# A change to a kernel

A Trainium2 kernel in raw Bass. Each change is traced through the code before it is run; then its result is given, and at the end why.

## The inputs

From the reference program:

~~~python
kernel_name = 'mk_decoder_postln_d2_seqx_r4_89a94b'
~~~

The reference program's inputs, by name, type and shape:

~~~text
x: float32 [8, 256, 512]
ctx_2048: float32 [8, 256, 512]
L0_attn_w_qkv: float32 [1536, 512]
L0_attn_w_out: float32 [512, 512]
L0_xattn_Wq: float32 [512, 512]
L0_xattn_bq: float32 [512]
L0_xattn_Wkv: float32 [512, 1024]
L0_xattn_bkv: float32 [1024]
L0_xattn_Wp: float32 [512, 512]
L0_xattn_bp: float32 [512]
L0_ffn_W0: float32 [2048, 512]
L0_ffn_bias0: float32 [2048]
L0_ffn_W1: float32 [512, 2048]
L0_ffn_bias1: float32 [512]
L1_attn_W_in: float32 [512, 1024]
L1_attn_conv_w: float32 [512, 512, 4]
L1_attn_conv_b: float32 [512]
L1_attn_W_x: float32 [512, 160]
L1_attn_W_dt: float32 [128, 512]
L1_attn_b_dt: float32 [512]
L1_attn_A_log: float32 [512, 16]
L1_attn_D: float32 [512]
L1_attn_W_out: float32 [512, 512]
L1_xattn_Wq: float32 [512, 512]
L1_xattn_Wg: float32 [512, 512]
L1_xattn_bg: float32 [512]
L1_xattn_Wkv: float32 [1024, 512]
L1_xattn_Wo: float32 [512, 512]
L1_ffn_gate: float32 [8, 512]
L1_ffn_expert_bias: float32 [8]
L1_ffn_w1: float32 [8, 256, 512]
L1_ffn_w2: float32 [8, 512, 256]
L1_ffn_w3: float32 [8, 256, 512]
L1_ffn_shared_w1: float32 [256, 512]
L1_ffn_shared_w2: float32 [512, 256]
L1_ffn_shared_w3: float32 [256, 512]
~~~

## The kernel

This version passes the check below. Parts that the changes do not touch are left out, as marked.

~~~python
from contextlib import ExitStack
import concourse.bass as bass
from concourse import mybir
F32 = mybir.dt.float32
F16 = mybir.dt.float16
BF16 = mybir.dt.bfloat16
F32R = mybir.dt.float32r
I32 = mybir.dt.int32
I16 = mybir.dt.int16
U8 = mybir.dt.uint8
ALU = mybir.AluOpType
ACT = mybir.ActivationFunctionType
AX = mybir.AxisListType
P = 128
B, S, D = 8, 256, 512
T = B * S
TT = T // P
TB = S // P
KD = D // P
H, HD = 16, 32
HQ = P // HD
EPS = 1e-5
SCALE = 1.0 / float(HD) ** 0.5
ROUND = 12582912.0
LN255 = 5.541263545158426
# ... lines 26 to 31 stand in the diff
    def __call__(self, ins):
        self.n += 1
        ins.then_inc(self.sem, 1)
        self.eng.wait_ge(self.sem, ONE + self.turn * self.per + self.n)
# ... lines 36 to 39 left out
        ins = v.bn_stats(ln.stats[:, t, :], y[:, t, :])
# ... lines 41 to 43 left out
def normalise_seen(v, chain, y, out, ln, n):
    for t in range(TB):
        ins = v.bn_aggr(ln.moments[:, t, :], ln.stats[:, t, :])
    chain(ins)
    v.tensor_scalar(ln.shifted[:, :], ln.moments[:, :, 1], EPS, None, ALU.add).then_inc(ln.shifted_ready, 1)
    v.wait_ge(ln.rstd_ready, ONE + n + 1)
    for t in range(TB):
        ins = v.tensor_scalar(out[:, t, :], y[:, t, :], ln.moments[:, t, 0:1], ln.rstd[:, t:t + 1],
                              ALU.subtract, ALU.mult)
    return ins
def inverse_root(g, ln, n):
    g.wait_ge(ln.shifted_ready, ONE + n + 1)
    g.tensor_tensor(ln.rstd[:, :], ln.shifted[:, :], ln.minus_half[:, :], ALU.pow).then_inc(ln.rstd_ready, 1)
# ... lines 57 to 59 left out
        self.moments = p.sb("moments", [P, TB, 2])
        self.shifted = p.sb("shifted", [P, TB])
        self.rstd = p.sb("rstd", [P, TB])
# ... lines 63 to 67 left out
def flat(a):
    return a.rearrange("p a b -> p (a b)")
# ... lines 70 to 78 left out
def to_features(pe, dst, w, at, xT, tiles=KD):
# ... lines 80 to 84 left out
def to_tokens(pe, dst, xT, w, at=0, width=D, tiles=KD, first=True, last=True):
# ... lines 86 to 92 left out
def inverse_roots(g, ln, count=B):
# ... lines 94 to 106 left out
def both_stored(stored, count):
    def wait(eng):
        for s in (0, 1):
            eng.wait_ge(stored[s], ONE + 16 * count)
# ... lines 111 to 122 left out
    def sb(self, name, shape, dt=F32):
        return self.stack.enter_context(self.nc.sbuf_tensor(f"{self.name}_{name}", shape, dt, side=self.side))
    def sb_scratch(self, name, shape, dt=F32):
        return self.scratch.enter_context(self.nc.sbuf_tensor(f"{self.name}_{name}", shape, dt, side=self.side))
    def ps(self, name, shape, dt=F32):
        return self.stack.enter_context(self.nc.psum_tensor(f"{self.name}_{name}", shape, dt))
    def sem(self, name, start=ONE):
        self.sems.append(self.nc.alloc_semaphore(name=f"{self.name}_{name}"))
        if start:
            self.nc.gpsimd.sem_inc(self.sems[-1], start)
        return self.sems[-1]
# ... lines 134 to 139 left out
        for sem in self.sems:
# ... lines 141 to 143 left out
def tokens(dram, b):
    return dram.rearrange("(b t p) d -> p b t d", p=P, t=TB)[:, bass.ds(b, 1), :, :].rearrange("p b t d -> p (b t) d")
# ... lines 146 to 150 left out
def self_attention(nc, A, x_in, x_out, hold):
    K, V, Y, Q = range(4)
    TURNS = 3 * KD + TB
    with Phase(nc, "sa", "left") as p:
        y_out = p.sb("y_out", [P, TB, D])
        y = p.sb("y", [P, TB, D])
        ln = Norm(p)
        consts = p.sem("consts"); mask_loaded = p.sem("mask_loaded"); w_loaded = [p.sem(f"w_{name}_loaded") for name in "qkv"]; wo_loaded = p.sem("wo_loaded")
        x_loaded = p.sem("x_loaded"); res_loaded = p.sem("res_loaded"); stored = p.sem("stored")
        wide_full = [p.sem(f"wide_full{i}") for i in (0, 1)]; wide_free = [p.sem(f"wide_free{i}") for i in (0, 1)]
        sc_ps = p.sem("sc_ps"); sc_read = p.sem("sc_read")
        neg_ready = p.sem("neg_ready"); prob_ready = p.sem("prob_ready"); normed = p.sem("normed")
# ... lines 163 to 169 stand in the diff
            v.wait_ge(ln.stats_seen, ONE + 2 * n)
            v.sem_inc(v_waited, 1)
            for t in range(TB):
                ins = v.bn_aggr(ln.moments[:, t, :], ln.stats[:, t, :])
            ins.then_inc(chain_y, 1)
            v.wait_ge(chain_y, ONE + n)
            v.tensor_scalar(ln.shifted[:, :], ln.moments[:, :, 1], EPS, None, ALU.add).then_inc(ln.shifted_ready, 1)
            v.wait_ge(ln.rstd_ready, ONE + n)
            v.wait_ge(stored, ONE + 16 * (n - 1))
            for t in range(TB):
                ins = v.tensor_scalar(y_out[:, t, :], y[:, t, :], ln.moments[:, t, 0:1], ln.rstd[:, t:t + 1],
# ... lines 181 to 187 left out
        def late_sync(sp):
            sp.wait_ge(y_done, ONE + B)
            sp.dma_start(tokens(x_out, B - 1), y_out[:, :, :]).then_inc(stored, 16)
# ... lines 191 to 194 left out
        ident = p.sb("ident", [P, P])
# ... lines 196 to 202 left out
        prob = [p.sb(f"prob{j}", [P, HQ, 3 * P]) for j in range(KD)]
        probT = [p.sb(f"probT{i}", [P, HQ, P]) for i in range(3)]
        top = p.sb("top", [P, HQ, 2])
        neg = [p.sb(f"neg{s}", [P, HQ, 2]) for s in (0, 1)]
# ... lines 207 to 214 stand in the diff
        tp = p.ps("tp", [P, HQ, P])
        block = p.block()
        def run(eng, step):
# ... lines 218 to 241 left out
        def _(sp):
            sp.dma_start(ident[:, :], A["ident"]).then_inc(consts, 16)
            sp.dma_start(x[:, :, :], tokens(x_in, 0)).then_inc(x_loaded, 16)
# ... lines 245 to 248 left out
            def step(n, s, post, back, after, later):
                if post:
                    sp.wait_ge(y_done, ONE + n - 1)
                    sp.dma_start(y[:, :, :], tokens(x_in, n - 1)).then_inc(res_loaded, 16)
                if later and not (isinstance(n, int) and n + 3 >= B):
                    sp.wait_ge(tp_ps, ONE + turn(n, 1, 3) + 1)
                    sp.dma_start(x[:, :, :], tokens(x_in, n + 3)).then_inc(x_loaded, 16)
                if post and not (isinstance(n, int) and n == B):
                    sp.wait_ge(y_done, ONE + n)
                    sp.dma_start(tokens(x_out, n - 1), y_out[:, :, :]).then_inc(stored, 16)
                if isinstance(n, int) and n == B - 3:
                    ahead.fetch_values(sp)
                if isinstance(n, int) and n == B - 2:
                    ahead.fetch(sp)
                    sp.wait_ge(stored, ONE + 32)
                    ahead.fetch_inputs(sp)
            run(sp, step)
# ... lines 266 to 282 stand in the diff
            def step(n, s, post, back, after, later):
                def scores(n, s, j):
                    pe.wait_ge(sc_read, ONE + n * KD + j)
                    if j == 0:
                        pe.wait_ge(wide_free[1], ONE + uses(n - 1, K) + 1)
                    for at, q_at, k_at, width in ((0, 0, 0, P), (P, P, 0, S)):
                        for r in range(HQ):
                            rows = slice(r * HD, (r + 1) * HD)
                            ins = pe.matmul(sc[:, r, at:at + width], q[s][rows, j, q_at:q_at + P],
                                            k[s][rows, j, k_at:k_at + width], start=True, stop=True,
                                            tile_position=(r * HD, 0))
                    ins.then_inc(sc_ps, 1)
                def turned(j, i, src):
                    pe.wait_ge(tp_sb, ONE + turn(n, j, i))
                    for r in range(HQ):
                        ins = pe.transpose(tp[:, r, :], src(r), ident[:, :])
# ... lines 299 to 303 left out
                def values(j):
# ... lines 305 to 308 left out
                    for to, t, part, start, stop in ((0, 0, 0, True, True), (1, 0, 1, True, False), (1, 1, 2, False, True)):
                        for r in range(HQ):
                            rows = slice(r * HD, (r + 1) * HD)
# ... lines 312 to 351 left out
                for j, use in enumerate((K, V, Y, Q)):
# ... lines 353 to 375 left out
                    if j < TB:
                        if later:
                            if j == 0:
                                pe.wait_ge(x_loaded, ONE + 16 * (n + 3))
# ... lines 380 to 386 left out
        def _(act):
# ... lines 388 to 397 left out
            def step(n, s, post, back, after, later):
                def keep(use, i):
# ... lines 400 to 405 left out
                    act.activation(out, src, ACT.Copy).then_inc(wide_free[i], 1)
# ... lines 407 to 415 left out
                for j, use in enumerate((K, V, Y, Q)):
# ... lines 417 to 428 left out
                    if back:
# ... lines 430 to 432 left out
                        act.activation(oT[s][:, j, :], oT_psum[:, :], ACT.Copy).then_inc(oT_sb, 1)
# ... lines 434 to 508 left out
def cross_projections(nc, A, x_in, keep):
    MOVES = 1 + TB * H // 8
    with Phase(nc, "xp", "right") as p:
# ... lines 512 to 522 left out
        x_loaded = [p.sem(f"x_loaded{s}") for s in (0, 1)]
# ... lines 524 to 533 left out
        def fetch(sp):
            sp.dma_start(keep.ident[:, :], A["ident"]).then_inc(consts, 16)
# ... lines 536 to 538 left out
        def fetch_values(sp):
            sp.dma_start(b_v[:, :], A["L0_xattn_bkv"][D:2 * D].rearrange("(k p) -> p k", p=P),
                         allow_slow_non_contiguous=True).then_inc(b_v_loaded, 16)
# ... lines 542 to 544 left out
        def load_x(sp, n, s):
            sp.dma_start(x[s][:, :, :], tokens(x_in, n)).then_inc(x_loaded[s], 16)
        def load_c(sp, n, s):
            sp.dma_start(cT[s][:, :, :], tiled(A["ctxT"])[:, :, bass.ds(n * S, S)]).then_inc(c_loaded[s], 16)
# ... lines 549 to 607 left out
        def _(pe):
# ... lines 609 to 632 left out
            def step(n, s, has_move):
# ... lines 634 to 642 left out
                pe.wait_ge(x_loaded[s], ONE + (n - s) * 8 + 16)
# ... lines 644 to 671 left out
            for i in range(B):
# ... lines 673 to 676 left out
                for t in range(TB):
                    for m in range(KD):
                        at = (i * TB + t) * P
# ... lines 680 to 683 left out
        def _(act):
            act.wait_ge(consts, ONE + 48)
            act.activation(keep.ident_b[:, :], keep.ident[:, :], ACT.Copy).then_inc(ident_b_ready, 1)
# ... lines 687 to 699 left out
            def step(n, s, has_move):
# ... lines 701 to 705 left out
                act.activation(flat(xT[:, :, :]), flat(wide[0][:, :, :]), ACT.Copy).then_inc(xT_sb, 1)
# ... lines 707 to 717 left out
        def _(v):
# ... lines 719 to 721 left out
            def step(n, s, has_move):
# ... lines 723 to 741 left out
                into, at = (vT[0], n * S) if static else (vT[1], (n - B // 2) * S)
# ... lines 743 to 758 left out
            def quarter(i, m):
                at = i % 2 * 2 * S
# ... lines 761 to 801 left out
def cross_heads(nc, keep):
    with Phase(nc, "xh", "left") as p:
# ... lines 804 to 812 left out
        waited = p.sem("waited"); v_ready = p.sem("v_ready")
        loaded = [p.sem(f"loaded{s}") for s in range(SLOTS)]; sp_waited = p.sem("sp_waited")
        def load(sp, h, s):
            for a in range(3):
                rows = slice(a * HD, (a + 1) * HD)
# ... lines 818 to 878 left out
        def _(pe):
# ... lines 880 to 884 left out
            def score_to_see(h, s, t, k, fresh=False):
                out, at, n = look(t, k)
# ... lines 887 to 1020 left out
def cross_output(nc, A, x_in, x_out, keep):
    with Phase(nc, "xo", "right") as p:
        y_out = [p.sb(f"y_out{s}", [P, TB, D]) for s in (0, 1)]
        ln = Norm(p)
# ... lines 1025 to 1029 left out
        x_loaded = [p.sem(f"x_loaded{s}") for s in (0, 1)]
        stored = [p.sem(f"stored{s}") for s in (0, 1)]
# ... lines 1032 to 1161 left out
def gelu_ffn(nc, A, x_in, x_out, hold):
# ... lines 1163 to 1166 left out
    with Phase(nc, "gf", "left") as p:
        hold.conv_at = (nc.sbuf_base + 31) // 32 * 32
        w0 = [p.sb(f"w0_{i}", [P, KD, F], F32R) for i in (0, 1)]
        w1 = [[p.sb(f"w1_first{i}", [P, KF // 2, D], F32R) for i in (0, 1)]]
        y_out = p.sb("y_out", [P, 2, TB, D])
        ln = Norm(p)
        b0 = p.sb("b0", [P, KF])
        b1 = p.sb("b1", [P, D])
        ident = p.sb("ident", [P, P])
# ... lines 1176 to 1181 left out
        x_loaded = [p.sem(f"x_loaded{s}") for s in (0, 1)]
        x_free = [p.sem(f"x_free{s}") for s in (0, 1)]
        stored = [p.sem(f"stored{s}") for s in (0, 1)]
        xT_ps = p.sem("xT_ps"); xT_half = p.sem("xT_half"); xT_sb = p.sem("xT_sb")
        hid_ps = p.sem("hid_ps"); hid_half = p.sem("hid_half"); hid_sb = p.sem("hid_sb")
        y_ps = p.sem("y_ps"); y_read = p.sem("y_read"); y_done = p.sem("y_done"); chain_v = p.sem("chain_v")
        chunks = [(A["W0T"], c) for c in range(KD)] + [(A["W1T"], c) for c in range(KD)]
# ... lines 1189 to 1192 left out
        def fetch(sp):
            sp.dma_start(ident[:, :], A["ident"]).then_inc(consts, 16)
            sp.dma_start(b1[:, :], over_partitions(A["L0_ffn_bias1"], D)).then_inc(consts, 16)
            sp.dma_start(b0[:, :], A["L0_ffn_bias0"].rearrange("(k p) -> p k", p=P),
                         allow_slow_non_contiguous=True).then_inc(consts, 16)
# ... lines 1198 to 1220 left out
        p.fetch, p.fetch_inputs, p.fetch_chunk, p.chunks = fetch, fetch_inputs, fetch_chunk, len(chunks)
# ... lines 1222 to 1241 left out
        p.sb("unused", [P, TB, D], F16)
# ... lines 1243 to 1387 left out
SUMMED = P + HQ
def state_space(nc, A, x_in, x_out, hold):
# ... lines 1390 to 1400 left out
    with Phase(nc, "ss", "right") as p:
# ... lines 1402 to 1404 left out
        ln = Norm(p)
        w_x = p.sb("w_x", [P, KD, DT + 2 * N])
        ident = p.sb("ident", [P, P])
# ... lines 1408 to 1415 left out
        x_loaded = p.sem("x_loaded"); res_loaded = p.sem("res_loaded"); stored = p.sem("stored")
# ... lines 1417 to 1424 left out
        def fetch(sp):
            sp.dma_start(ident[:, :], A["ident"]).then_inc(consts, 16)
            sp.dma_start(w_in[:, :, :], tiled(A["L1_attn_W_in"])).then_inc(w_loaded, 16)
            for tile, name in ((b_conv, "L1_attn_conv_b"), (b_dt, "L1_attn_b_dt"), (skip, "L1_attn_D")):
                sp.dma_start(tile[:, :], A[name].rearrange("(k p) -> p k", p=P),
                             allow_slow_non_contiguous=True).then_inc(consts, 16)
# ... lines 1431 to 1469 left out
        xs = [p.sb(f"xs{s}", [P, KD, S]) for s in (0, 1)]
# ... lines 1471 to 1482 left out
        hold.kv = [flat(a[:, :, :])[:, 0:KD * SUMMED] for a in (delta[0], du[0])]
# ... lines 1484 to 1508 left out
        def place(s, j):
# ... lines 1510 to 1568 left out
        def _(pe):
            pe.wait_ge(consts, ONE + 80)
            pe.wait_ge(w_loaded, ONE + 16)
            def step(q, s, post, back, mid, front):
# ... lines 1573 to 1616 left out
                def piece(k):
# ... lines 1618 to 1729 left out
                    else:
                        if front:
                            wait_read(pe, q, s, XC1)
                            if static and n == -2:
                                pe.wait_ge(padded, ONE + 1)
# ... lines 1735 to 1763 left out
                def results(t):
# ... lines 1765 to 1811 left out
        def _(act):
            act.wait_ge(consts, ONE + 80)
            act.activation(flat(a[:, :, :]), flat(a[:, :, :]), ACT.Exp).then_inc(a_exp, 1)
            def step(q, s, post, back, mid, front):
                n = q * 2 + s
                static = isinstance(q, int)
                def decays(q, s, k):
                    c = chunk_of(q, s, k)
                    if k == 0:
                        act.wait_ge(delta_ready, ONE + q * 2 + s + 1)
                        if isinstance(q, int) and q * 2 + s == 0:
                            act.wait_ge(a_ready, ONE + 1)
                            act.wait_ge(padded, ONE + 1)
# ... lines 1825 to 1836 left out
                def copy(out, src, j):
                    act.activation(out, src, ACT.Copy).then_inc(freed[place(s, j)], 1)
# ... lines 1839 to 1843 left out
                def early_keep(b, j, last_j):
                    at = (KD - 1) * SUMMED
                    copy(hold.kv[b][:, 0:at], wait_filled(act, q, s, j)[:, 0:at], j)
                    copy(hold.kv[b][:, at:], wait_filled(act, q, s, last_j)[:, 0:SUMMED], last_j)
                def early_features(t, j):
                    src = wait_filled(act, q, s, j)
                    act.activation(early_exp[:, t, :], src[:, :], ACT.Relu, scale=-1.0)
                    act.activation(early_relu[:, t, :], src[:, :], ACT.Relu).then_inc(freed[place(s, j)], 1)
                    wait_read(act, q, s, j)
                    act.activation(early_exp[:, t, :], early_exp[:, t, :], ACT.Exp, scale=-1.0).then_inc(keys_ready, 1)
                for k in range(N):
                    if k == 2 and mid:
# ... lines 1856 to 1861 left out
                        convolved(src, (0, 1)).then_inc(freed[place(1 - s, CONV_A)], 1)
                    if k == 6:
                        if mid:
                            convolved(wait_filled(act, q, s, CONV_B), (2, 3)).then_inc(freed[place(s, CONV_B)], 1)
# ... lines 1866 to 1909 left out
                    if k == 10 and mid:
                        for i in (0, 1):
# ... lines 1912 to 1918 left out
                            ins.then_inc(freed[place(s, Z + i)], 1)
                        wait_read(act, q, s, Z + 1)
                        act.activation(flat(soft[:, :, :]), flat(soft[:, :, :]), ACT.Exp, scale=-1.0).then_inc(exp_z, 1)
                        act.wait_ge(exp_z, ONE + n + 2)
                        act.activation(flat(soft[:, :, :]), flat(soft[:, :, :]), ACT.Ln, bias=1.0).then_inc(ln_z, 1)
# ... lines 1924 to 1940 left out
                    if k == 14 and mid:
                        for t in range(TB):
                            src = wait_filled(act, q, s, GATE + t)
                            act.activation(gate[1 - s][:, t, :], src[:, :], ACT.Silu).then_inc(freed[place(s, GATE + t)], 1)
# ... lines 1945 to 1993 left out
        def _(v):
# ... lines 1995 to 1999 left out
            ins.then_inc(padded, 1)
            v.wait_ge(a_exp, ONE + 1)
            v.tensor_scalar(flat(a[:, :, :]), flat(a[:, :, :]), -1.0, None, ALU.mult).then_inc(a_ready, 1)
            def step(q, s, post, back, mid, front):
                n = q * 2 + s
                static = isinstance(q, int)
                def scan(k):
# ... lines 2007 to 2009 left out
                    v.tensor_tensor_scan(flat(state[k % RING][:, :, :]), flat(decay[k % RING][:, :, :]),
                                         flat(state[k % RING][:, :, :]), 0.0, ALU.mult, ALU.add).then_inc(scanned, 1)
# ... lines 2012 to 2021 left out
                for k in range(N):
# ... lines 2023 to 2029 left out
                    if k in (8, 10) and post:
# ... lines 2031 to 2034 left out
                        v.tensor_tensor(y[:, t, :], src[:, :], y[:, t, :], ALU.add).then_inc(freed[place(s, j)], 1)
# ... lines 2036 to 2050 left out
def linear_attention(nc, A, x_in, x_out, hold):
    SMALL = 1e-6
    with Phase(nc, "la", "left") as p:
        assert (nc.sbuf_base + 31) // 32 * 32 == hold.conv_at
        p.sb("under_w_conv", [P, KD * KD * D])
        ln = Norm(p)
        ident = p.sb("ident", [P, P])
        mask = p.sb("mask", [P, SUMMED])
        consts = p.sem("consts"); w_loaded = p.sem("w_loaded"); kv_loaded = p.sem("kv_loaded"); ones_set = p.sem("ones_set")
        x_loaded = [p.sem(f"x_loaded{s}") for s in (0, 1)]
        c_loaded = [p.sem(f"c_loaded{s}") for s in (0, 1)]
        x_free = [p.sem(f"x_free{s}") for s in (0, 1)]
        stored = [p.sem(f"stored{s}") for s in (0, 1)]
# ... lines 2064 to 2068 left out
        oT_ps = p.sem("oT_ps"); oT_sb = p.sem("oT_sb"); y_ps = p.sem("y_ps"); y_read = p.sem("y_read"); y_done = p.sem("y_done")
# ... lines 2070 to 2079 left out
        def load_c(sp, n, s):
            sp.dma_start(cT[s][:, :, :], tiled(A["ctxT"])[:, :, bass.ds(n * S, S)]).then_inc(c_loaded[s], 16)
        def load_x(sp, n, s):
            sp.dma_start(x[s][:, :, :], tokens(x_in, n)).then_inc(x_loaded[s], 16)
        def fetch(sp):
            sp.dma_start(ident[:, :], A["ident"]).then_inc(consts, 16)
# ... lines 2086 to 2094 left out
        def late_vector(v):
            last = Chain(v, chain_y, 3, B - 1)
            last.n = 1
            normalise(v, last, y, y_out[1], ln, B - 1).then_inc(y_done, 1)
# ... lines 2099 to 2101 left out
        def late_sync(sp):
            sp.wait_ge(y_done, ONE + B)
            sp.dma_start(tokens(x_out, B - 1), y_out[1][:, :, :]).then_inc(stored[1], 16)
# ... lines 2105 to 2110 left out
        y_out = [p.sb(f"y_out{s}", [P, TB, D]) for s in (0, 1)]
# ... lines 2112 to 2134 left out
        def _(sp):
# ... lines 2136 to 2150 left out
            for n in range(B - 1):
# ... lines 2152 to 2154 left out
                if n == B - 2:
                    ahead.fetch(sp)
                    for s in (0, 1):
                        sp.wait_ge(stored[s], ONE + 16)
                    ahead.fetch_inputs(sp)
                sp.wait_ge(y_done, ONE + n + 1)
                sp.dma_start(tokens(x_out, n), y_out[n % 2][:, :, :]).then_inc(stored[n % 2], 16)
# ... lines 2162 to 2168 left out
        def _(pe):
            pe.wait_ge(consts, ONE + 64)
            pe.wait_ge(ones_set, ONE + 1)
            def step(n, s, has_y, back, keys):
                if keys:
# ... lines 2174 to 2177 left out
                    to_tokens(pe, w[1], cT[s], w_kv, at=D).then_inc(v_ps, 1)
                if isinstance(n, int) and n == 0:
                    pe.wait_ge(w_loaded, ONE + 48)
                if has_y:
                    pe.wait_ge(o_sb, ONE + n)
                    transpose_tokens(pe, as_features(w[2]), o, ident).then_inc(oT_ps, 1)
                if back:
                    pe.wait_ge(x_loaded[s], ONE + (n - s) * 8 + 16)
# ... lines 2186 to 2188 left out
                    transpose_tokens(pe, as_features(w[0]), x[s], ident).then_inc(xT_ps, 1)
                if has_y:
                    pe.wait_ge(oT_sb, ONE + n)
                    to_tokens(pe, w[2], oT, w_o).then_inc(y_ps, 1)
# ... lines 2193 to 2218 left out
        def _(act):
            def step(n, s, has_y, back, keys):
                if keys:
# ... lines 2222 to 2224 left out
                    act.activation(val[:, :, 0:P], flat(w[1][:, :, :]).rearrange("p (k d) -> p k d", d=P),
                                   ACT.Copy).then_inc(v_sb, 1)
                if has_y:
                    act.wait_ge(oT_ps, ONE + n)
                    act.activation(flat(oT[:, :, :]), flat(w[2][:, :, :]), ACT.Copy).then_inc(oT_sb, 1)
                if back:
                    act.wait_ge(xT_ps, ONE + n + 1)
                    act.activation(flat(xT[:, :, :]), flat(w[0][:, :, :]), ACT.Copy).then_inc(xT_sb, 1)
# ... lines 2233 to 2235 left out
                    act.activation(flat(g[:, :, :]), flat(g[:, :, :]), ACT.Tanh, scale=0.5).then_inc(g_sb, 1)
# ... lines 2237 to 2239 left out
        def _(v):
# ... lines 2241 to 2243 left out
            def step(n, s, has_y, back, keys):
                chain = Chain(v, chain_v, 3, n)
                def feature_map(turn, at, ps_ready, src, dst, ready):
                    v.wait_ge(ps_ready, ONE + at + 1)
                    v.tensor_scalar(low[:, :], flat(src[:, :, :]), 0.0, None, ALU.min).then_inc(low_ready, 1)
# ... lines 2249 to 2251 left out
                    v.wait_ge(ready, ONE + at + 1)
                if keys:
                    feature_map(n * 2 - EARLY, n - EARLY, k_ps, w[0], k, k_sb)
                if has_y:
                    last = Chain(v, chain_y, 3, n - 1)
                    v.wait_ge(y_ps, ONE + n)
# ... lines 2258 to 2260 left out
                    v.wait_ge(stored[1 - s], ONE + (n - 1 - (1 - s)) * 8)
                    if back:
                        normalise(v, last, y, y_out[1 - s], ln, n - 1).then_inc(y_done, 1)
                        last.end()
                if back:
# ... lines 2266 to 2290 left out
                                          each_head(by_heads[:, :, KD - 1, :], TB), ALU.mult))
                    v.wait_ge(g_sb, ONE + n + 1)
                    v.scalar_tensor_tensor(flat(o[:, :, :]), flat(g[:, :, :]), 1.0, flat(o[:, :, :]),
# ... lines 2294 to 2300 stand in the diff
    REGION = T
# ... lines 2302 to 2308 stand in the diff
    U32 = mybir.dt.uint32
    with Phase(nc, "ex", "right") as p:
        ln = Norm(p)
        w1 = p.sb("w1", [P, E * KD, HID], BF16)
        w3 = p.sb("w3", [P, E * KD, HID], BF16)
        w2 = p.sb("w2", [P, E * KH, D], BF16)
# ... lines 2315 to 2317 left out
        router = p.sb("router", [P, KD, E])
        bias = p.sb("bias", [P, E])
        order = p.sb("order", [P, E])
        ident = p.sb("ident", [P, P])
        below = p.sb("below", [P, P])
# ... lines 2323 to 2338 stand in the diff
            sp.dma_start(x[n % SLOTS_X][:, :, :], tokens(x_in, n)).then_inc(x_loaded[n % SLOTS_X], 16)
        def fetch_experts(g):
            for tile, name in ((w1, "w1T"), (w3, "w3T"), (w2, "w2T")):
                g.dma_start(tile[:, :, :], tiled(A[name])).then_inc(e_loaded, 16)
        def fetch(sp):
            sp.dma_start(ident[:, :], A["ident"]).then_inc(consts, 16)
            sp.dma_start(order[:, :], A["order"]).then_inc(consts, 16)
            sp.dma_start(bias[:, :], over_partitions(A["L1_ffn_expert_bias"], E)).then_inc(consts, 16)
# ... lines 2347 to 2355 left out
        x += [p.sb(f"x{s}", [P, TB, D]) for s in range(2, SLOTS_X)]
# ... lines 2357 to 2359 left out
        one = p.sb("one", [P, E])
        base = p.sb("base", [P, E])
        numbers = p.sb("numbers", [P, BLOCKS])
        score = [p.sb(f"score{s}", [P, TB, E]) for s in (0, 1)]
        left = p.sb("left", [P, TB, E])
        same = p.sb("same", [P, TB, E])
        best = p.sb("best", [P, TB])
        pick = p.sb("pick", [P, B, 2, TB, E])
        both = p.sb("both", [P, B, TB, E], BF16)
        before = p.sb("before", [P, TT + 1, E], BF16)
        rank = p.sb("rank", [P, TB, E])
        part = p.sb("part", [P, 2, TB, E])
# ... lines 2372 to 2379 stand in the diff
        past = p.sb("past", [P, BLOCKS, E])
        expert = p.sb("expert", [P, BLOCKS])
        skipped = p.sb("skipped", [P, BLOCKS])
        digits = p.sb("digits", [P, WORDS, PER_WORD])
        powers = p.sb("powers", [P, WORDS, PER_WORD])
        word = p.sb("word", [P, WORDS])
        rows_at = p.sb("rows_at", [P, BLOCKS], I32)
        experts_at = p.sb("experts_at", [P, WORDS], I32)
# ... lines 2388 to 2402 stand in the diff
        xin = [p.ps(f"xin{i}", [P, D]) for i in range(TB)]
        logits, counts = y_psum[:, 0, 0:TB * E], y_psum[:, 0, 0:E]
# ... lines 2405 to 2411 stand in the diff
        @block.sync
        def _(sp):
            behind.late_sync(sp)
            behind.finish(sp)
            for n in range(2, B):
                if n >= SLOTS_X:
                    sp.wait_ge(xT_ps, ONE + n - SLOTS_X + 1)
                    sp.wait_ge(xs_ready, ONE + n - SLOTS_X + 1)
                load_x(sp, n)
            sp.wait_ge(tab_ready, ONE + 1)
            def load_rows(j):
# ... lines 2423 to 2473 stand in the diff
            g.wait_ge(e_loaded, 48)
        @block.tensor
        def _(pe):
            pe.wait_ge(consts, ONE + 80)
            def turn_input(n):
                pe.wait_ge(x_loaded[n % SLOTS_X], ONE + 16 * (n // SLOTS_X + 1))
                pe.wait_ge(xT_sb, ONE + n)
                for t, bank in enumerate(xin):
                    for c in range(KD):
                        ins = pe.transpose(bank[:, c * P:(c + 1) * P], x[n % SLOTS_X][:, t, c * P:(c + 1) * P], ident[:, :])
                ins.then_inc(xT_ps, 1)
            def route(n):
                pe.wait_ge(xT_sb, ONE + n + 1)
                pe.wait_ge(r_exp, ONE + n)
                for t in range(TB):
                    for c in range(KD):
                        ins = pe.matmul(logits[:, t * E:(t + 1) * E], xT[n][:, c, t * P:(t + 1) * P],
                                        router[:, c, :], start=(c == 0), stop=(c == KD - 1))
                ins.then_inc(r_ps, 1)
            def count_earlier(n):
# ... lines 2494 to 2498 left out
                for t in range(TB):
                    out = ranks[n == B - 1][:, t * E:(t + 1) * E]
# ... lines 2501 to 2508 left out
            def load_experts():
                pe.wait_ge(tab_ready, ONE + 1)
                return [pe.value_load(experts_at[0:1, i:i + 1], min_val=0, max_val=E ** PER_WORD - 1) for i in range(WORDS)]
# ... lines 2512 to 2518 stand in the diff
                        .rearrange("p e k n -> p (e k) n")
                    ins = to_features(pe, dst, by_expert, 0, rowT[j % 4], KH)
                ins.then_inc(up_ps, 1)
            def contract(j, e):
# ... lines 2523 to 2525 left out
                by_expert = w2[:, :, :].rearrange("p (e k) n -> p e k n", e=E)[:, bass.ds(e, 1), :, :]\
# ... lines 2527 to 2532 left out
            def add_shared(n):
                if n == 0:
                    pe.wait_ge(oe_ready, ONE + BLOCKS)
                elif n < PAIRS:
                    pe.wait_ge(hid_ready, ONE + B + BLOCKS)
                else:
                    pe.wait_ge(y_done, ONE + n - PAIRS + 1)
                for t in range(TB):
                    out = sums[n % PAIRS][t]
                    for c in range(KD):
                        pe.matmul(out[:, c * P:(c + 1) * P], xT[n][:, c, t * P:(t + 1) * P], ident[:, :],
                                  is_transpose=True, start=(c == 0), stop=False, skip_group_check=True)
                    for k in range(KH):
# ... lines 2546 to 2552 stand in the diff
                                        stop=(i == 1), skip_group_check=True)
                ins.then_inc(y_ps, 1)
            for n in (0, 1):
# ... lines 2556 to 2590 left out
            for n in range(B):
                add_results(n)
                if n >= 1 and n + PAIRS - 1 < B:
                    add_shared(n + PAIRS - 1)
        @block.scalar
        def _(act):
            act.wait_ge(consts, ONE + 80)
            def front(n):
                act.wait_ge(xT_ps, ONE + n + 1)
                for t, bank in enumerate(xin):
                    ins = act.activation(xT[n][:, :, t * P:(t + 1) * P], bank[:, :].rearrange("p (a c) -> p a c", c=P),
                                         ACT.Copy)
                ins.then_inc(xT_sb, 1)
            def odds(n):
                act.wait_ge(r_ps, ONE + n + 1)
                if n >= 2:
                    act.wait_ge(placed, ONE + n - 1)
                act.activation(flat(score[n % 2][:, :, :]), logits, ACT.Exp, scale=-1.0).then_inc(r_exp, 1)
# ... lines 2609 to 2618 stand in the diff
                act.wait_ge(up_ps, ONE + n + 1)
                if n >= 2:
                    act.wait_ge(hid_ready, ONE + n - 1)
                act.activation(flat(shared1[n % 2][:, :, :]), flat(up1[n % 2][:, :, :]), ACT.Silu).then_inc(act_ready, 1)
            def gate(j):
# ... lines 2624 to 2626 left out
                act.activation(flat(act1[j % 2][:, :, :]), flat(up1[j % 2][:, :, :]), ACT.Silu).then_inc(act_ready, 1)
# ... lines 2628 to 2650 left out
        def _(v):
# ... lines 2652 to 2662 left out
            v.tensor_scalar(base[:, :], order[:, :], -float(REGION), float(E * REGION), ALU.mult, ALU.add).then_inc(made, 1)
# ... lines 2664 to 2731 left out
            def take(j):
                v.wait_ge(down, ONE + j + 1)
                if j >= 3:
                    v.wait_ge(oe_sent[j % 3], 16 * TB * (j // 3))
                v.tensor_copy(oe[j % 3][:, :, :], y_psum[:, :, :]).then_inc(oe_ready, 1)
            def normal(n):
                chain = Chain(v, chain_y, 2, n)
                v.wait_ge(y_ps, ONE + n + 1)
                for t in range(TB):
                    ins = v.bn_stats(ln.stats[:, t, :], sums[n % PAIRS][t])
                chain(ins)
                for t in range(TB):
# ... lines 2744 to 2754 stand in the diff
            choose(0)
            behind.late_vector(v)
            choose(1)
            multiply_shared(0)
# ... lines 2759 to 2772 left out
            for j in range(BLOCKS):
# ... lines 2774 to 2776 left out
            take(BLOCKS - 1)
            for n in range(B):
                normal(n)
def decoder(nc, A, out):
    keep, hold = Phase(nc, "xa", "right"), Phase(nc, "hold", "right")
    keep.ident = keep.sb("ident", [P, P])
    keep.ident_b = keep.sb("ident_b", [P, P], BF16)
    keep.q_scale = keep.sb("q_scale", [P, TT, H])
    keep.v_scale = keep.sb("v_scale", [P, KD])
    keep.qT = nc.dram_tensor("xa_qT", [D, T], BF16, kind="Internal").ap()
    keep.kT = nc.dram_tensor("xa_kT", [H, 3 * HD, T], BF16, kind="Internal").ap()
# ... lines 2788 to 2799 stand in the diff
            phases[i - 2].zero()
        if i == 4:
            keep.close()
# ... lines 2803 to 2808 left out
    hold.close()
    nc.all_engine_barrier()
    for p in phases[-2:] + [hold]:
# ... lines 2812 to 2841 left out
def kernel(**inputs):
# ... lines 2843 to 2847 left out
    A = {k[3:]: nc.dram_tensor(k, a.shape, mybir.dt.from_np(a.dtype), kind="ExternalInput").ap()
# ... lines 2849 to 2851 left out
    result = run_bass_kernel_spmd(nc, [arrays], core_ids=[0])
    return result.results[0]["out"].reshape(B, S, D)
~~~

## The check

Each version is built for the chip and then run in the instruction-level simulator with its race detector on. The run must end, and the outputs must be finite and agree with the reference within bounds. A version can fail by a data race, a semaphore race, a deadlock, NaN or inf, wrong values, a read of memory that it has not written, or a refusal by the build. The simulator fills memory that was never written with NaN and refuses most reads of bytes that still belong to an earlier tile.

## Change 1, to the kernel above

~~~diff
--- before.py
+++ after.py
@@ -26,6 +26,8 @@
 NEG = -1e30
 ONE = 1
 EXPERT_ROWS = (8 + 1) * T
+UNUSED = 8
+ROW = 512 + 32
 class Chain:
     def __init__(self, eng, sem, per=0, turn=0):
         self.eng, self.sem, self.per, self.turn, self.n = eng, sem, per, turn, 0
@@ -163,7 +165,7 @@
         tp_ps = p.sem("tp_ps"); tp_sb = p.sem("tp_sb")
         oT_ps = p.sem("oT_ps"); oT_sb = p.sem("oT_sb"); y_done = p.sem("y_done")
         chain_s = p.sem("chain_s"); chain_n = p.sem("chain_n"); chain_y = p.sem("chain_y"); v_waited = p.sem("v_waited")
-        zeros_set = p.sem("zeros_set")
+        unused_set = p.sem("unused_set")
         def finish(eng):
             eng.wait_ge(stored, ONE + 16 * B)
         def shifted(v, n):
@@ -207,8 +209,7 @@
         total = [p.sb(f"total{s}", [P, HQ, 2]) for s in (0, 1)]
         inv = p.sb("inv", [P, HQ, 2])
         oT = [p.sb(f"oT{s}", [P, KD, S]) for s in (0, 1)]
-        zeros = p.sb("zeros", [P, 4096], BF16)
-        unused = p.sb("unused", [P, EXPERT_ROWS // P], mybir.dt.int32)
+        unused = p.sb("unused", [P, UNUSED, ROW], BF16)
         oT_psum = p.ps("oT_psum", [P, S])
         wide = [p.ps(f"wide{i}", [P, D]) for i in (0, 1)]
         sc = p.ps("sc", [P, HQ, D])
@@ -266,17 +267,18 @@
         @block.gpsimd
         def _(g):
             g.memset(ln.minus_half[:, :], -0.5).then_inc(ln.half_set, 1)
-            g.memset(zeros[:, :], 0.0).then_inc(zeros_set, 1)
-            g.iota(unused[:, :], [[1, unused.shape[-1]]], base=2 * T, channel_multiplier=unused.shape[-1]).then_inc(zeros_set, 1)
+            g.memset(unused[:, :, :], 0.0).then_inc(unused_set, 1)
             g.wait_ge(ln.half_set, ONE + 1)
-            g.wait_ge(zeros_set, ONE + 2)
-            g.dma_start(hold.names_in.rearrange("(p r) o -> p (r o)", p=P), unused[:, :].bitcast(hold.names_in.dtype)).then_inc(hold.zeroed, 16)
-            chunks = hold.rows_in.rearrange("(p r) d -> p (r d)", p=P).rearrange("p (c n) -> p c n", n=zeros.shape[-1])
+            g.wait_ge(unused_set, ONE + 1)
+            g.iota(unused[:, :, D:D + 2].bitcast(mybir.dt.int32)[:, :, 0], [[1, UNUSED]], base=2 * T, channel_multiplier=UNUSED)\
+                .then_inc(unused_set, 1)
+            g.wait_ge(unused_set, ONE + 2)
+            chunks = hold.rows_in.rearrange("(p r) d -> p (r d)", p=P).rearrange("p (c n) -> p c n", n=UNUSED * ROW)
             for n in range(B - 1):
                 inverse_root(g, ln, n)
                 for c in range(3 * n, min(3 * n + 3, chunks.shape[1])):
-                    g.dma_start(chunks[:, c, :], zeros[:, :]).then_inc(hold.zeroed, 16)
-            g.wait_ge(hold.zeroed, 16 * (chunks.shape[1] + 1))
+                    g.dma_start(chunks[:, c, :], flat(unused[:, :, :])).then_inc(hold.zeroed, 16)
+            g.wait_ge(hold.zeroed, 16 * chunks.shape[1])
         @block.tensor
         def _(pe):
             pe.wait_ge(consts, ONE + 16)
@@ -2294,7 +2296,7 @@
                                            ALU.add, ALU.mult).then_inc(o_sb, 1)
                     chain.end()
             steps(v, step)
-def experts(nc, A, x_in, x_out, rows_in, names_in):
+def experts(nc, A, x_in, x_out, rows_in):
     E = 8
     HID = 256
     KH = HID // P
@@ -2302,7 +2304,7 @@
     BLOCKS = 2 * T // S + E - 1
     SLOTS_X = 5
     PAIRS = 4
-    NAMES = 4
+    NAME = slice(D, D + 2)
     PER_WORD = 8
     WORDS = -(-BLOCKS // PER_WORD)
     I32 = mybir.dt.int32
@@ -2323,16 +2325,16 @@
         x = [p.sb(f"x{s}", [P, TB, D]) for s in (0, 1)]
         consts = p.sem("consts"); s_loaded = p.sem("s_loaded"); e_loaded = p.sem("e_loaded", start=0)
         x_loaded = [p.sem(f"x_loaded{s}") for s in range(SLOTS_X)]
-        stored = [p.sem(f"stored{s}") for s in (0, 1)]
+        stored = p.sem("stored")
         made = p.sem("made"); xT_ps = p.sem("xT_ps"); xT_sb = p.sem("xT_sb"); r_ps = p.sem("r_ps"); r_exp = p.sem("r_exp")
         chosen = p.sem("chosen"); cum_ps = p.sem("cum_ps"); placed = p.sem("placed"); xs_ready = p.sem("xs_ready")
         scattered = [p.sem(f"scattered{s}", start=0) for s in (0, 1)]
         count_ps = p.sem("count_ps"); tab_ready = p.sem("tab_ready")
-        row_loaded = [p.sem(f"row_loaded{i}") for i in range(4)]
+        block_loaded = [p.sem(f"block_loaded{i}") for i in range(4)]
         up_ps = p.sem("up_ps"); act_ready = p.sem("act_ready"); hid_ready = p.sem("hid_ready"); down = p.sem("down")
-        name_loaded = [p.sem(f"name_loaded{i}") for i in range(NAMES)]; named = p.sem("named")
+        padded = p.sem("padded"); named = p.sem("named")
         oe_ready = p.sem("oe_ready"); oe_sent = [p.sem(f"oe_sent{i}", start=0) for i in range(3)]
-        got = [p.sem(f"got{i}") for i in range(PAIRS)]
+        got = [p.sem(f"got{n}") for n in range(B)]
         y_ps = p.sem("y_ps"); y_done = p.sem("y_done")
         chain_c = p.sem("chain_c"); chain_r = p.sem("chain_r"); chain_p = p.sem("chain_p"); chain_t = p.sem("chain_t"); chain_y = p.sem("chain_y")
         def load_x(sp, n):
@@ -2372,8 +2374,7 @@
         weight = [p.sb(f"weight{s}", [P, 2, TB]) for s in (0, 1)]
         place_f = p.sb("place_f", [P, B, 2, TB])
         place = p.sb("place", [P, B, 2, TB], U32)
-        names = p.sb("names", [P, B, 2, TB], U32)
-        name = [p.sb(f"name{i}", [P, TB], U32) for i in range(NAMES)]
+        name = p.sb("name", [P, BLOCKS, TB, 2], BF16)
         blocks = p.sb("blocks", [P, E])
         blocks_i = p.sb("blocks_i", [P, E], I32)
         ends = p.sb("ends", [P, E])
@@ -2388,15 +2389,16 @@
         xT = [p.sb(f"xT{n}", [P, KD, S]) for n in range(B)]
         shared1 = [p.sb(f"shared1_{i}", [P, KH, S]) for i in (0, 1)]
         shared = [p.sb(f"shared{n}", [P, KH, S]) for n in range(B)]
-        xs = [p.sb(f"xs{s}", [P, 2, TB, D], BF16) for s in (0, 1)]
+        xs = [p.sb(f"xs{s}", [P, 2, TB, ROW], BF16) for s in (0, 1)]
         rowT = [p.sb(f"rowT{i}", [P, KD, S], BF16) for i in range(4)]
         act1 = [p.sb(f"act1_{i}", [P, KH, S], BF16) for i in (0, 1)]
         hid = [p.sb(f"hid{i}", [P, KH, S], BF16) for i in (0, 1)]
         oe = [p.sb(f"oe{i}", [P, TB, D], BF16) for i in range(3)]
         result = [flat(t[:, :, :]).bitcast(BF16).rearrange("p (t n) -> p t n", t=TB) for t in x]
-        result += [t[:, :, :, :].rearrange("p i t d -> p (i t d)").rearrange("p (t n) -> p t n", t=TB) for t in xs]
+        result += [t[:, :, :, :].rearrange("p i t d -> p (i t d)")[:, 0:2 * TB * D].rearrange("p (t n) -> p t n", t=TB)
+                   for t in xs]
         result.append(p.sb("result7", [P, TB, 2 * D], BF16)[:, :, :])
-        y_out = [p.sb(f"y_out{s}", [P, TB, D]) for s in (0, 1)]
+        y_out = [t.rearrange("p t n -> p (t n)").bitcast(ident.dtype).rearrange("p (t d) -> p t d", t=TB) for t in result]
         y_psum = p.ps("y_psum", [P, TB, D])
         up1 = [p.ps(f"up1_{i}", [P, KH, S]) for i in (0, 1)]
         up3 = [p.ps(f"up3_{i}", [P, KH, S]) for i in (0, 1)]
@@ -2405,7 +2407,7 @@
         ranks = [y_psum[:, 1, 0:TB * E], xin[1][:, 0:TB * E]]
         sums = [[y_psum[:, 0, :], y_psum[:, 1, :]]] + [[flat(u[i][:, :, :]) for i in (0, 1)] for u in (up1, up3)]
         sums.append([bank[:, :] for bank in xin])
-        results = nc.dram_tensor("ex_results", [2 * T + (E + 1) * REGION, D], BF16, kind="Internal").ap()
+        results = nc.dram_tensor("ex_results", [2 * T + UNUSED * P, D], BF16, kind="Internal").ap()
         block = p.block()
         def block_rows(dram, at):
             return dram[bass.ds(at, S), :].rearrange("(t p) d -> p t d", p=P)
@@ -2423,51 +2425,49 @@
                 at = sp.value_load(rows_at[0:1, j:j + 1], min_val=0, max_val=EXPERT_ROWS - S)
                 if j == 0:
                     for s in (0, 1):
-                        sp.wait_ge(scattered[s], 16 * 4 * TB * B // 2)
+                        sp.wait_ge(scattered[s], 16 * 2 * TB * B // 2)
                 if j >= 4:
                     sp.wait_ge(up_ps, ONE + B + j - 3)
-                sp.dma_start_transpose(rowT[j % 4][:, :, :], rows_in[bass.ds(at, S), :]).then_inc(row_loaded[j % 4], 16)
-                if j >= NAMES:
-                    sp.wait_ge(oe_sent[(j - NAMES) % 3], 16 * TB * ((j - NAMES) // 3 + 1))
-                sp.dma_start(name[j % NAMES][:, :], names_in[bass.ds(at, S), :].rearrange("(t p) o -> p (t o)", p=P),
-                             allow_slow_non_contiguous=True).then_inc(name_loaded[j % NAMES], 16)
+                rows = rows_in[bass.ds(at, S), :]
+                sp.dma_start(name[:, j, :, :], rows[:, NAME].rearrange("(t p) o -> p t o", p=P),
+                             allow_slow_non_contiguous=True).then_inc(block_loaded[j % 4], 16)
+                sp.dma_start_transpose(rowT[j % 4][:, :, :], rows[:, 0:D]).then_inc(block_loaded[j % 4], 16)
             for j in range(BLOCKS):
                 load_rows(j)
             for i in range(3):
                 sp.wait_ge(oe_sent[i], 16 * TB * ((BLOCKS - 1 - i) // 3 + 1))
             for n in range(B):
-                if n >= PAIRS:
-                    sp.wait_ge(y_ps, ONE + n - PAIRS + 1)
                 sp.dma_start(result[n], results[n * 2 * S:(n + 1) * 2 * S, :]
-                             .rearrange("(t p c) d -> p t (c d)", p=P, c=2)).then_inc(got[n % PAIRS], 16)
+                             .rearrange("(t p c) d -> p t (c d)", p=P, c=2)).then_inc(got[n], 16)
             for n in range(B):
                 sp.wait_ge(y_done, ONE + n + 1)
-                sp.dma_start(tokens(x_out, n), y_out[n % 2][:, :, :]).then_inc(stored[n % 2], 16)
-            for s in (0, 1):
-                sp.wait_ge(stored[s], ONE + 16 * (B // 2))
+                sp.dma_start(tokens(x_out, n), y_out[n][:, :, :]).then_inc(stored, 16)
+            sp.wait_ge(stored, ONE + 16 * B)
         @block.gpsimd
         def _(g):
             behind.late_pool(g)
             g.memset(ln.minus_half[:, :], -0.5).then_inc(ln.half_set, 1)
-            g.iota(names[:, :, :, :].bitcast(I32), [[2 * S, B], [1, 2], [2 * P, TB]], base=0, channel_multiplier=2).then_inc(named, 1)
+            for s in (0, 1):
+                g.memset(xs[s][:, :, :, D:ROW], 0.0).then_inc(padded, 1)
             g.wait_ge(ln.half_set, ONE + 1)
-            g.wait_ge(named, ONE + 1)
+            g.wait_ge(padded, ONE + 2)
             for n in range(B):
+                if n >= 2:
+                    g.wait_ge(scattered[n % 2], 16 * 2 * TB * (n // 2))
+                g.iota(xs[n % 2][:, :, :, NAME].bitcast(I32)[:, :, :, 0], [[1, 2], [2 * P, TB]], base=2 * S * n,
+                       channel_multiplier=2).then_inc(named, 1)
+                g.wait_ge(named, ONE + n + 1)
                 g.wait_ge(placed, ONE + n + 1)
                 g.wait_ge(xs_ready, ONE + n + 1)
                 for i in (0, 1):
                     for t in range(TB):
                         g.indirect_dma_start(rows_in, bass.IndirectOffsetOnAxis(ap=place[:, n, i, t:t + 1], axis=0),
                                              xs[n % 2][:, i, t, :], None).then_inc(scattered[n % 2], 16)
-                for i in (0, 1):
-                    for t in range(TB):
-                        g.indirect_dma_start(names_in, bass.IndirectOffsetOnAxis(ap=place[:, n, i, t:t + 1], axis=0),
-                                             names[:, n, i, t:t + 1], None).then_inc(scattered[n % 2], 16)
             for j in range(BLOCKS):
-                g.wait_ge(name_loaded[j % NAMES], ONE + 16 * (j // NAMES + 1))
+                g.wait_ge(block_loaded[j % 4], ONE + 32 * (j // 4 + 1))
                 g.wait_ge(oe_ready, ONE + j + 1)
                 for t in range(TB):
-                    g.indirect_dma_start(results, bass.IndirectOffsetOnAxis(ap=name[j % NAMES][:, t:t + 1], axis=0),
+                    g.indirect_dma_start(results, bass.IndirectOffsetOnAxis(ap=name[:, j, t, :].bitcast(U32), axis=0),
                                          oe[j % 3][:, t, :], None).then_inc(oe_sent[j % 3], 16)
             for n in range(B):
                 inverse_root(g, ln, n)
@@ -2512,7 +2512,7 @@
             def expert(j):
                 return pe.snap((words[j // PER_WORD] >> (3 * (j % PER_WORD))) & (E - 1), min_val=0, max_val=E - 1)
             def expand(j, e):
-                pe.wait_ge(row_loaded[j % 4], ONE + 16 * (j // 4 + 1))
+                pe.wait_ge(block_loaded[j % 4], ONE + 32 * (j // 4 + 1))
                 pe.wait_ge(hid_ready, ONE + B + j - 1)
                 for dst, w in ((up1[j % 2], w1), (up3[j % 2], w3)):
                     by_expert = w[:, :, :].rearrange("p (e k) n -> p e k n", e=E)[:, bass.ds(e, 1), :, :]\
@@ -2546,7 +2546,7 @@
                         pe.matmul(out, shared[n][:, k, t * P:(t + 1) * P], s2[:, k, :], start=False, stop=False,
                                   skip_group_check=True)
             def add_results(n):
-                pe.wait_ge(got[n % PAIRS], ONE + 16 * (n // PAIRS + 1))
+                pe.wait_ge(got[n], ONE + 16)
                 for t in range(TB):
                     for i in (0, 1):
                         ins = pe.matmul(sums[n % PAIRS][t], ident_b[:, :], result[n][:, t, i * D:(i + 1) * D], start=False,
@@ -2609,10 +2609,10 @@
             def scale(n):
                 act.wait_ge(placed, ONE + n + 1)
                 if n >= 2:
-                    act.wait_ge(scattered[n % 2], 16 * 4 * TB * (n // 2))
+                    act.wait_ge(scattered[n % 2], 16 * 2 * TB * (n // 2))
                 for i in (0, 1):
                     for t in range(TB):
-                        ins = act.activation(xs[n % 2][:, i, t, :], x[n % SLOTS_X][:, t, :], ACT.Copy,
+                        ins = act.activation(xs[n % 2][:, i, t, 0:D], x[n % SLOTS_X][:, t, :], ACT.Copy,
                                              scale=weight[n % 2][:, i, t:t + 1])
                 ins.then_inc(xs_ready, 1)
             def gate_shared(n):
@@ -2744,11 +2744,9 @@
                     ins = v.bn_aggr(ln.moments[:, t, :], ln.stats[:, t, :])
                 chain(ins)
                 v.tensor_scalar(ln.shifted[:, :], ln.moments[:, :, 1], EPS, None, ALU.add).then_inc(ln.shifted_ready, 1)
-                if n >= 2:
-                    v.wait_ge(stored[n % 2], ONE + 16 * (n // 2))
                 v.wait_ge(ln.rstd_ready, ONE + n + 1)
                 for t in range(TB):
-                    ins = v.tensor_scalar(y_out[n % 2][:, t, :], sums[n % PAIRS][t], ln.moments[:, t, 0:1], ln.rstd[:, t:t + 1],
+                    ins = v.tensor_scalar(y_out[n][:, t, :], sums[n % PAIRS][t], ln.moments[:, t, 0:1], ln.rstd[:, t:t + 1],
                                           ALU.subtract, ALU.mult)
                 ins.then_inc(y_done, 1)
                 chain.end()
@@ -2788,12 +2786,11 @@
     after = [nc.dram_tensor(f"x_after_{name}", [T, D], F32, kind="Internal").ap()
              for name in ("self_attention", "cross_attention", "gelu_ffn", "state_space", "linear_attention")]
     hold.zeroed = hold.sem("zeroed", start=0)
-    hold.rows_in = nc.dram_tensor("ex_rows_in", [EXPERT_ROWS, D], BF16, kind="Internal").ap()
-    hold.names_in = nc.dram_tensor("ex_names_in", [EXPERT_ROWS, 1], mybir.dt.uint32, kind="Internal").ap()
+    hold.rows_in = nc.dram_tensor("ex_rows_in", [EXPERT_ROWS, ROW], BF16, kind="Internal").ap()
     stages = [self_attention(nc, A, A["x"], after[0], hold), cross_projections(nc, A, after[0], keep), cross_heads(nc, keep),
               cross_output(nc, A, after[0], after[1], keep), gelu_ffn(nc, A, after[1], after[2], hold),
               state_space(nc, A, after[2], after[3], hold), linear_attention(nc, A, after[3], after[4], hold),
-              experts(nc, A, after[4], out, hold.rows_in, hold.names_in)]
+              experts(nc, A, after[4], out, hold.rows_in)]
     phases = [next(stages[0])]
     for i, stage in enumerate(stages):
         if i >= 2:
~~~

### Trace

1. The diff, in order.
- Constants: `UNUSED = 8`, `ROW = 544`.
- self_attention: `zeros` and the int32 `unused` become one `unused` [P, 8, 544] BF16, `zeros_set` becomes `unused_set`, and the pool fills it and sends chunks of 4352 elements to `rows_in`.
- experts: `names_in` goes, `NAME` is columns 512:514, and `stored` becomes one semaphore. `row_loaded` and `name_loaded` merge into `block_loaded`, `padded` is new, and `got` has eight.
- Tiles: `names` is dropped, `name` is [P, 23, 2, 2], `xs` rows are 544 wide, `y_out` becomes a view of `result`, and `results` shrinks to 2T + 1024 rows.
- Sync, pool, PE, ACT and vector: counts change. The `y_ps` wait before loading `result`, the `oe_sent` wait before loading `name` and the `stored` wait before `y_out` are removed.
- decoder: `rows_in` is [18432, 544].

2. Does the fill cover `rows_in`? Each partition holds 144 rows, 144 × 544 = 78336 elements. Divided by 4352 that is 18 chunks. The loop takes c = 0..2 at n = 0 and 15..17 at n = 5; n = 6 takes none. The wait `16 * chunks.shape[1]` is 288, and 18 DMAs give 288. The tile is 8704 bytes against 8192 + 576 before, so space shrinks.

3. Is the in-place name legal and ordered? The memset raises `unused_set` to 2, the pool waits for `ONE + 1`, iota raises it to 3, and the pool waits for `ONE + 2` before any DMA. Column 512 is byte 1024 and a row is 1088 bytes, both multiples of 4, so the int32 view steps 272 words. The memset/iota pair needs that semaphore, and has it.

4. Which names do unused rows carry? 4096 + 8p + r with r = 0..7, so 4096..5119. `results` has 4096 + 1024 = 5120 rows, so every index is in bounds. Bits such as 0x13FF in a bf16 low half are finite, and the high half is 0.

5. Names are no longer unique. Global rows 0..143 share eight names, and a 256-row block spans two or three partitions' ranges. A partly filled block therefore scatters several unused rows to one row of `results`, within one DMA and between the t = 0 and t = 1 DMAs. Before, the multiplier 144 kept them distinct. The Trainium skill, on DMA, says that a repeated scatter index leaves one writer's data. Are those rows read? The readback takes `n * 2 * S:(n + 1) * 2 * S`, ending at 4096. Rows from 4096 up are never read, so values are safe. What remains is whether a detector that resolves run-time indices reports the unordered writes. The passing code already issues unordered scatters into the same tensor, so a whole-tensor rule cannot be in force, but an exact-index rule is not excluded.

6. Real rows. iota for xs gives 512n + 2p + i + 256t. The readback `(t p c)` at batch n gives 512n + 256t + 2p + c, which agrees. The scatter sends the whole 544-wide row, and `rows_in` is also 544 wide.

7. xs writers. The pool memsets columns 512:544 of both slots, `padded` goes to 3, and the wait is `ONE + 2`. At n = 0 iota follows, with `named` wait 2. At n = 2 the pool first waits `scattered[0]` ≥ 64, and four scatters of 16 give 64. At n = 7 the wait is `scattered[1]` ≥ 192, three earlier users. ACT writes only `0:D` with the same threshold. The two engines are unordered with each other, but columns 0..511 and 512..513 share no byte. The scatter waits both `named` and `xs_ready`.

8. Sync's total: `16 * 2 * TB * B // 2` = 256, and each slot gets 4 batches × 64 = 256. Good before the first block load.

9. `block_loaded`: each block adds 32. Slot 0 reaches 33 for j = 0 and 65 for j = 4, while j = 22 uses slot 2 and needs 1 + 32 × 6 = 193; j = 2, 6, …, 22 are six loads. Can j = 4 fill j = 0's count? Sync waits `up_ps` ≥ `ONE + B + 1`, which follows `expand(0)`, which waited for 33. So both DMAs of block 0 have landed first, and pool's wait for 33 cannot be met by a mixture.

10. Name lifetime. The removed `oe_sent` wait guarded the four-slot ring; `name[:, j]` now has 23 places, so nothing is overwritten. The offset (2j + t) × 4 bytes is word-aligned, and the U32 view is [P, 1].

11. Transpose source: `rows[:, 0:D]` is 256 × 512 two-byte elements at a pitch of 1088 bytes, 34 × 32. The destination and dtype are unchanged, and all transposes remain on sync. Nothing in the stated constraints excludes a pitched DRAM source.

12. Removed `y_ps` wait before `result[n]`, n ≥ 4. result[4] is x[4]. Its last readers are the transposes and `scale`; the complete `scattered` totals follow all `scale` calls. result[5] and result[6] are xs, read last by scatters counted in those totals and written by pool before them. result[7] is its own tile. No load needs PE's later sums. `got[n]` has one DMA each and waits 17.

13. `y_out[n]` as a view: result is 2048 bf16 = 1024 fp32 = TB × D. The xs tile has 2176 elements, cut to 2048, and its 2176-element row halves to 1088 fp32. The vector write of `y_out[n]` follows `v.wait_ge(y_ps, ONE + n + 1)`, raised by the last matmul reading `result[n]`. No later DMA loads that slot, and each `y_out` is stored once, so the old `stored` wait has no role. The final `stored` wait is 129, eight stores.

14. Space and semaphores: y_out frees 8192 bytes; xs grows by 2 × 256 bytes. In experts, stored −1, name_loaded −4, padded +1, got +4, net zero. Uses of `hold.names_in` in omitted lines cannot be checked.

15. Weighing: all counts, shapes and lifetimes close. The riskiest new access is the shared sink rows of step 5; the readback range ending at 4096 closes their values, and only an index-exact race report could stop it. The forecast is a pass, with a data race as the alternative.

Verdict before the run: it passes the check (chance of passing: 72 in 100).

### Result

The version failed with a data race.

~~~text
RaceCondition: Single-core race (core 0)
WRITE(ex_xs1) without proper synchronization with prior op READ(la_y_out0) that updates la_stored0 to 65, but this WRITE only waited on la_stored0 >= 49 since its last clear or decrement (3 increments before that are not counted). The prior op is SDMA packets on HWDGE queue of SP (qSPDynamicHW) engines 0,1,2,3,4,5,6,7,8,9,10,11,12,13,14,15 (#567 on engine 0).
Prior Instruction I-28120 :  SP DMACopy wait:S[la_y_done]>=8 out=[dt.float32@x_after_linear_attention_set+786432:[[512, 128], [65536, 2], [1, 512]]] in=[dt.float32@la_y_out0_set:[[1024, 128], [512, 2], [1, 512]]] queue=qSPDynamicHW mode=Copy oob_is_err=True cce_op=AluOpType.bypass single_packet=False ant_dge_precooked=True  update:S[la_stored0]+=16
Current Instruction I-29324 :  PL Memset out=[dt.bfloat16@ex_xs1_set+512:[[2176, 128], [544, 4], [1, 32]]] mode=Const constant=0  update:S[ex_padded]++1
~~~

## Trying a fix

Pool's new memset of `ex_xs1` reuses bytes of `la_y_out0`. Linear attention stores batches 0, 2, 4, 6 from that buffer: 1 + 4 × 16 = 65. The memset is covered only to 49, the count that `v.wait_ge(stored[1 - s], ONE + (n - 1 - (1 - s)) * 8)` gives before batch 6 is written. `behind.finish` is called on SP alone, while Pool goes from `behind.late_pool(g)` straight to the memsets that the change added. Step 7 checked only writers inside the phase. Pool has to see the finished stores itself: `behind.finish(g)` before the memsets supplies that, likely for both buffers. ACT's `scale` writes the same, now wider `xs`; no printed wait ties its first write to those stores, so a wait for `padded` covers it too.

~~~diff
--- before.py
+++ after.py
@@ -2448,4 +2448,5 @@
             behind.late_pool(g)
             g.memset(ln.minus_half[:, :], -0.5).then_inc(ln.half_set, 1)
+            behind.finish(g)
             for s in (0, 1):
                 g.memset(xs[s][:, :, :, D:ROW], 0.0).then_inc(padded, 1)
@@ -2609,4 +2610,6 @@
             def scale(n):
                 act.wait_ge(placed, ONE + n + 1)
+                if n == 0:
+                    act.wait_ge(padded, ONE + 2)
                 if n >= 2:
                     act.wait_ge(scattered[n % 2], 16 * 2 * TB * (n // 2))
~~~

After the waits, both memsets and the first `scale` follow the stores that reach 65. No cycle appears: `late_pool` precedes Pool's wait, `late_vector` follows `choose(0)`, and `late_sync` precedes SP's loads. Counts and space do not change. The body of `finish` is left out and is taken to work on any engine, as in self_attention. A hidden fault remains possible in the repeated unused names, the pitched transpose or the reused `result` tiles, so a pass is likely rather than certain. Chance of passing: 77 in 100.

The patched version failed with a data race.

~~~text
RaceCondition: Single-core race (core 0)
WRITE(ex_results) without proper synchronization with prior op WRITE(ex_results) that updates ex_oe_sent1 to 16, but this WRITE only waited on ex_oe_sent1 >= 0 since its last clear or decrement (9 increments before that are not counted). Both are SDMA packets (numbered per (queue, engine) ring, over the whole run, in the order their producers registered them): prior is packet #55 on SWDGE queue 0 (qPoolDynamic) engine 14; current is packets on SWDGE queue 0 (qPoolDynamic) engines 0,2,4,6 (#56 on engine 0): one is a single packet on engine 14 and the other is sprayed over several engines, of wh [cut]
[cut]
~~~

### A second try, on top of the first

The run shows that the first fault no longer appears; another that it hid now shows. The message, cut at its end, names two unordered writes to `ex_results`: the earlier raises `ex_oe_sent1` to 16, the later waited for 0. Recounted: count 16 is the first scatter of block 1, and its two scatters, like neighbouring blocks, have no wait between them, so their rows must be distinct. The single iota is sent in all 18 chunks. Row 144p + 8c + r therefore carries 4096 + 8p + r whatever c is, and each name occurs 18 times. Step 5 found this and left it open. A repair has to supply distinct names: rewrite the tile's name column per chunk with 1024c added, after the previous DMA has read it, and give `results` EXPERT_ROWS spare rows again.

~~~diff
--- before.py
+++ after.py
@@ -271,11 +271,13 @@
             g.wait_ge(ln.half_set, ONE + 1)
             g.wait_ge(unused_set, ONE + 1)
-            g.iota(unused[:, :, D:D + 2].bitcast(mybir.dt.int32)[:, :, 0], [[1, UNUSED]], base=2 * T, channel_multiplier=UNUSED)\
-                .then_inc(unused_set, 1)
-            g.wait_ge(unused_set, ONE + 2)
             chunks = hold.rows_in.rearrange("(p r) d -> p (r d)", p=P).rearrange("p (c n) -> p c n", n=UNUSED * ROW)
             for n in range(B - 1):
                 inverse_root(g, ln, n)
                 for c in range(3 * n, min(3 * n + 3, chunks.shape[1])):
+                    if c:
+                        g.wait_ge(hold.zeroed, 16 * c)
+                    g.iota(unused[:, :, D:D + 2].bitcast(mybir.dt.int32)[:, :, 0], [[1, UNUSED]],
+                           base=2 * T + c * UNUSED * P, channel_multiplier=UNUSED).then_inc(unused_set, 1)
+                    g.wait_ge(unused_set, ONE + 2 + c)
                     g.dma_start(chunks[:, c, :], flat(unused[:, :, :])).then_inc(hold.zeroed, 16)
             g.wait_ge(hold.zeroed, 16 * chunks.shape[1])
@@ -2408,5 +2410,5 @@
         sums = [[y_psum[:, 0, :], y_psum[:, 1, :]]] + [[flat(u[i][:, :, :]) for i in (0, 1)] for u in (up1, up3)]
         sums.append([bank[:, :] for bank in xin])
-        results = nc.dram_tensor("ex_results", [2 * T + UNUSED * P, D], BF16, kind="Internal").ap()
+        results = nc.dram_tensor("ex_results", [2 * T + EXPERT_ROWS, D], BF16, kind="Internal").ap()
         block = p.block()
         def block_rows(dram, at):
~~~

Names 4096 + 1024c + 8p + r run from 4096 to 22527, each once, inside 22528 rows; the low half 0x57FF is still a finite bf16. The waits for 16c and `ONE + 2 + c` order each iota after the memset and the last DMA, and before its own DMA. No SBUF or semaphore is added. The reused `result` tiles and the `y_out` views have not been shown clean by either run, so some later fault may remain, though their recounted lifetimes close. Chance of passing: 82 in 100.

The patched version passed the check.

The run passes the whole set of hunks, not on a chip; the ACT hunk was never tested alone and may over-order. Both faults are cured, with the single name iota, the overlap of the fill's DMAs and the smaller `results` given up. The first try rests on lines that are left out: the body of linear attention's `finish` was guessed. Corrections: "straight to the memsets" skips `ln.minus_half`; between blocks Pool does wait, on `block_loaded` and `oe_ready`, not on the scatters; `g.wait_ge(unused_set, ONE + 1)` orders iota after the memset.

## Why change 1 failed

The deciding rule is the first message's: a compute engine's write over bytes that an SP DMA reads must be ordered, by its own wait or through another engine, after that read's completion. The Trainium skill's DMA page says that only the full increment shows completion. Before the change, Pool did not write `xs` at all; it only scattered from it, after `xs_ready`. Pool likely inherited the lower count from Vector through `ln.shifted_ready`, before `behind.late_pool(g)`. A chip could be harmed as well (not run): zeros could enter the batch 6 rows while the DMA reads them.

The second fault has its own rule. Nothing orders one DMA's write after another's across engines, and within one ring a write is not ordered after an earlier write. Scatters in flight together must therefore name different rows, and so must the indices of one scatter where their data differ, since no wait can go between its writes. Before the change the iota stepped 144 names per partition over all of `names_in`, so every unused row had its own row in `results`. On a chip the repeated rows would hold one writer's data or another's, but the readback never reaches them.

The trace in hindsight. Step 7 went wrong. It took "The pool memsets columns 512:544 of both slots" and checked only the later iota, ACT and scatter. It assumed the bytes were free at the start of the phase. Step 15 then claimed that all "lifetimes close". Its "only an index-exact race report could stop it" was false too: the first report was about the bytes of `ex_xs1`, not about repeated rows.

The printed code showed the danger. Pool has only `behind.late_pool(g)` and the `minus_half` memset before it, while Sync calls `behind.finish(sp)` before loading batches 2 and up. The extra x slots come from the later `x += [...]`, and `xs` is allocated after that, apart from the early tiles. ACT's first write of `xs1` was likely behind the previous phase through lines that are left out.

Step 5 had the other fault in hand. It rightly kept the values safe, because the readback ends at 4096, but it left open whether the checker compares rows. The second run shows that writes to rows nobody reads are still reported. The passing code's unordered scatters were no evidence that shared rows are allowed, since their rows were distinct. The forecast named a data race as the alternative, yet gave it too little weight. The recounted totals 288, 256, 193 and 2176 hold, and the patched version leaves them as they are.

To carry over. When a change adds an early write on another engine to a tile allocated late in an overlapping phase, find what orders that write after the previous phase's last use of the bytes, not just the waits among the tile's new users. When it makes scatter targets repeat, keep the rows distinct within one scatter, and between scatters either order the writes or keep the rows distinct, even if nobody reads them.
